# A change to a kernel

A Trainium2 kernel in Tile for eight cores. Each change is traced through the code before it is run; then its result is given, and at the end why.

## The inputs

From the reference program:

~~~python
kernel_name = 'mk_adj_resnorm_d2_adj_r2_a782b7'
_drawn_inputs = setup_float32
def setup_float32(seed: int=0):
    np.random.seed(seed)
    _w = jnp.asarray
    def _rec_inputs():
        import jax
        import jax.numpy as jnp
        _gk = jax.random.key(0)
        x = -0.0002928 + 1 * jax.random.normal(jax.random.fold_in(_gk, 1), (2048, 512), jnp.float32)
        _a = jax.random.bernoulli(jax.random.fold_in(_gk, 2), 0.00390625, (2048, 2048))
        _af = _a.astype(jnp.float32)
        adj = _af
        return (x, adj)
    x, adj = _rec_inputs()
    def _L0_gnn_setup():
        import jax, jax.numpy as jnp
        import numpy as np
        N = 2048
        D_IN = 512
        H = 16
        DH = D_IN // H
        ALPHA = 0.2
        MASK_VAL = -65500.0
        key = jax.random.key(0)
        ks = jax.random.split(key, 7)
        x = jax.random.normal(ks[0], (N, D_IN), dtype=jnp.float32)
        adj = jax.random.randint(ks[1], (N, N), 0, 2).astype(jnp.float32)
        s = 1.0 / np.sqrt(D_IN)
        W_seq = jax.random.normal(ks[2], (D_IN, D_IN), dtype=jnp.float32) * s
        a1 = jax.random.normal(ks[3], (DH,), dtype=jnp.float32) / np.sqrt(DH)
        a2 = jax.random.normal(ks[4], (DH,), dtype=jnp.float32) / np.sqrt(DH)
        W_out = jax.random.normal(ks[5], (D_IN, D_IN), dtype=jnp.float32) * s
        b_out = jax.random.normal(ks[6], (D_IN,), dtype=jnp.float32) * 0.01
        return {'x': x, 'adj': adj, 'W_seq': W_seq, 'a1': a1, 'a2': a2, 'W_out': W_out, 'b_out': b_out}
    _L0_gnn_all = _L0_gnn_setup()
    _L0_gnn_in = {k: v for k, v in _L0_gnn_all.items() if k in ('W_seq', 'a1', 'a2', 'W_out', 'b_out')}
    del _L0_gnn_all
    def _L1_gnn_setup():
        import jax, jax.numpy as jnp
        import numpy as np
        N = 4096
        D = 512
        def adjacent_mat(adj):
            adj = adj + jnp.eye(adj.shape[0], dtype=adj.dtype)
            deg = jnp.sum(adj, axis=1)
            dinv = jnp.where(deg > 0, deg ** (-0.5), 0.0).astype(adj.dtype)
            return dinv[:, None] * adj * dinv[None, :]
        key = jax.random.key(0)
        k1, k2 = jax.random.split(key)
        x = jax.random.normal(k1, (N, D), dtype=jnp.float32)
        Coefficient2 = 1e-08 * jnp.ones((N, N), dtype=jnp.float32)
        A = jax.random.uniform(k2, (N, N), dtype=jnp.float32)
        return {'x': x, 'Coefficient2': Coefficient2, 'A': A}
    _L1_gnn_all = _L1_gnn_setup()
    _L1_gnn_in = {k: v for k, v in _L1_gnn_all.items() if k in ()}
    del _L1_gnn_all
    return {'x': x, 'adj': adj, 'L0_gnn_W_seq': _L0_gnn_in['W_seq'], 'L0_gnn_a1': _L0_gnn_in['a1'], 'L0_gnn_a2': _L0_gnn_in['a2'], 'L0_gnn_W_out': _L0_gnn_in['W_out'], 'L0_gnn_b_out': _L0_gnn_in['b_out']}
def setup_float32(seed=0):
    import zlib
    import numpy as np
    out = dict(_drawn_inputs(seed))
    spreads = {}
    factors = {}
    for name, (base, spread) in spreads.items():
        noise = np.random.default_rng([zlib.crc32(name.encode()), seed]).standard_normal(out[name].shape)
        drawn = base * np.exp(spread * noise) if base else spread * noise
        out[name] = jnp.asarray(drawn.astype(out[name].dtype))
    for name, factor in factors.items():
        out[name] = (out[name] * factor).astype(out[name].dtype)
    return out
def setup_inputs():
    return {k: jnp.asarray(v).astype(jnp.bfloat16) for k, v in setup_float32(0).items()}
~~~

## The kernel

This version passes the check below.

~~~python
from contextlib import ExitStack
from concourse import mybir
import concourse.bass as bass
from concourse.masks import make_identity
from concourse.replica_groups import get_cc_xor_peer_info
BF = mybir.dt.bfloat16
F32 = mybir.dt.float32
ALU = mybir.AluOpType
ACTF = mybir.ActivationFunctionType
AX = mybir.AxisListType
N, D, H, DH = 2048, 512, 16, 32
R = 256
JT = 16
HE = 9
HA = H - HE
NP = 4
HV = DH + 1
VW = H * HV
HW = HE * HV + 1
FW = VW + 2 * H
GROUPS = [list(range(8))]
LN_EPS = 1e-5
CLAMP = 24.5
S2MAX = 30.0
FAR = 1048576.0
ITILES = ((0, 96), (96, 96), (192, 64))
NC = 4
CW = D // NC
def input_shard_spec():
    return {}
def kernel(tc, ins, outs):
    nc = tc.nc
    x_in, adj = ins["x"], ins["adj"]
    w_in, a1_in, a2_in = ins["L0_gnn_W_seq"], ins["L0_gnn_a1"], ins["L0_gnn_a2"]
    wo_in, b_in = ins["L0_gnn_W_out"], ins["L0_gnn_b_out"]
    out = outs[0]
    with ExitStack() as ctx:
        cst = ctx.enter_context(tc.tile_pool(name="cst", bufs=1))
        wk = ctx.enter_context(tc.tile_pool(name="wk", bufs=2))
        ps = ctx.enter_context(tc.tile_pool(name="ps", bufs=5, space=bass.MemoryType.PSUM))
        ap_ = ctx.enter_context(tc.tile_pool(name="ap_", bufs=1, space=bass.MemoryType.PSUM))
        sh = ctx.enter_context(tc.tile_pool(name="sh", bufs=1))
        big = ctx.enter_context(tc.tile_pool(name="big", bufs=2))
        ctx.enter_context(tc.manual_schedule())
        V, A, G, P = nc.vector, nc.scalar, nc.gpsimd, nc.tensor
        def bank(shape, dt, name):
            return ps.tile(shape, dt, name=name, tag="bank")
        def held(i, shape, dt, name):
            return ap_.tile(shape, dt, name=name, tag=f"att{i}")
        x_sb = cst.tile([128, 2, D], BF, name="x_sb")
        w_sb = cst.tile([128, 4, D], BF, name="w_sb")
        wo_sb = cst.tile([128, 4, D], BF, name="wo_sb")
        ar = cst.tile([128, 3, N], BF, name="ar")
        ac = cst.tile([128, JT, R], BF, name="ac")
        a12 = cst.tile([128, 2, DH], BF, name="a12")
        b_bc = cst.tile([128, D], BF, name="b_bc")
        A.dma_start(a12[:, 0, :], a1_in[:].partition_broadcast(128))
        A.dma_start(a12[:, 1, :], a2_in[:].partition_broadcast(128))
        for i in range(2):
            nc.sync.dma_start(w_sb[:, 2 * i:2 * i + 2], w_in.rearrange("(k p) f -> p k f", p=128)[:, 2 * i:2 * i + 2])
        pid = nc.sync.partition_id()
        nc.sync.dma_start(x_sb[:], x_in[bass.ds(pid * R, R), :].rearrange("(t p) f -> p t f", p=128))
        for q, (lo, n) in enumerate(ITILES):
            nc.sync.dma_start(ar[0:n, q, :], adj[bass.ds(pid * R + lo, n), :])
        zero = cst.tile([128, 512], BF, name="zero")
        V.memset(zero[:], 0.0)
        warm = bank([128, 512], F32, "warm")
        def keep_warm(n):
            for _ in range(n):
                P.matmul(warm[:], zero[:, 0:128], zero[:], start=True, stop=True)
        keep_warm(8)
        tiny = cst.tile([128, 1], F32, name="tiny")
        A.activation(tiny[:], zero[:, 0:1], ACTF.Exp)
        ident = cst.tile([128, 128], BF, name="ident")
        make_identity(nc, ident[:])
        ident2 = cst.tile([128, 128], BF, name="ident2")
        ones = cst.tile([128, 128], BF, name="ones")
        V.memset(ones[:], 1.0)
        mhalf = cst.tile([128, 2], F32, name="mhalf")
        V.memset(mhalf[:], -0.5)
        wa = cst.tile([128, 4, 112], BF, name="wa")
        V.memset(wa[:], 0.0)
        mr = sh.tile([128, 3, N], BF, name="mr", tag="b")
        V.memset(mr[64:96, 2, :], 0.0)
        V.tensor_scalar(out=ident2[:], in0=ident[:], scalar1=2.0, scalar2=None, op0=ALU.mult)
        dg = cst.tile([128, 3, HE, 96], BF, name="dg")
        G.memset(dg[64:96, 2], 0.0)
        G.memset(dg[96:112], -1.0)
        G.affine_select(out=dg[96:112].rearrange("p q h i -> p q h i"), in_=dg[96:112], compare_op=ALU.is_equal, fill=0.0, base=0,
                        pattern=[[0, 3], [-1, HE], [0, 96]], channel_multiplier=1)
        dm = cst.tile([128, DH], BF, name="dm")
        bm = cst.tile([128, 4], BF, name="bm")
        with nc.allow_low_precision("sums of an identity"):
            V.tensor_reduce(out=dm[:], in_=ident[:].rearrange("p (g d) -> p d g", d=DH), axis=AX.X, op=ALU.add)
            V.tensor_reduce(out=bm[:], in_=ident[:].rearrange("p (g d) -> p g d", d=DH), axis=AX.X, op=ALU.add)
        ad = cst.tile([128, 2, DH], BF, name="ad")
        V.tensor_tensor(out=ad[:], in0=a12[:], in1=dm[:].unsqueeze(1).to_broadcast([128, 2, DH]), op=ALU.mult)
        acol = cst.tile([128, 2], F32, name="acol")
        V.tensor_reduce(out=acol[:], in_=ad[:], axis=AX.X, op=ALU.add)
        blk = cst.tile([128, 2, 4], BF, name="blk")
        V.tensor_tensor(out=blk[:], in0=acol[:].unsqueeze(2).to_broadcast([128, 2, 4]), in1=bm[:].unsqueeze(1).to_broadcast([128, 2, 4]), op=ALU.mult)
        wT = cst.tile([128, 4, D], BF, name="wT")
        pw = [bank([128, 2, D], BF, f"pw{i}") for i in range(2)]
        for k in range(4):
            for c in range(4):
                P.transpose(pw[c // 2][:, c % 2, k * 128:(k + 1) * 128], w_sb[:, k, c * 128:(c + 1) * 128], ident[:])
        A.copy(wT[:, 0:2], pw[0][:])
        V.tensor_copy(wT[:, 2:4], pw[1][:])
        xT = cst.tile([128, 4, R], BF, name="xT")
        px = bank([128, 2, 4, 128], BF, "px")
        for t in range(2):
            for k in range(4):
                P.transpose(px[:, t, k, :], x_sb[:, t, k * 128:(k + 1) * 128], ident[:])
        for t in range(2):
            V.tensor_copy(xT[:, :, t * 128:(t + 1) * 128], px[:, t])
        pwa = bank([128, 4, 4, 2, 4], F32, "pwa")
        for k in range(4):
            for c in range(4):
                P.matmul(pwa[:, k, c], wT[:, c, k * 128:(k + 1) * 128], blk[:], start=True, stop=True, skip_group_check=True)
        V.tensor_copy(wa[:, :, 96:112].rearrange("p k (c g) -> p k c g", g=4), pwa[:, :, :, 1, :])
        s1w = cst.tile([128, 4, H], BF, name="s1w")
        A.copy(s1w[:].rearrange("p k (c g) -> p k c g", g=4), pwa[:, :, :, 0, :])
        A.copy(wa[:, :, 0:HA], s1w[:, :, HE:H])
        A.copy(wa[:, :, HA:H], s1w[:, :, 0:HE])
        seq = [held(t, [128, D], F32, f"seq{t}") for t in range(2)]
        sc = held(2, [128, 2, H], F32, "sc")
        def project(t):
            for k in range(4):
                P.matmul(seq[t][:], xT[:, k, t * 128:(t + 1) * 128], w_sb[:, k, :], start=(k == 0), stop=(k == 3))
        project(0)
        for t in range(2):
            for k in range(4):
                P.matmul(sc[:, t, :], xT[:, k, t * 128:(t + 1) * 128], wa[:, k, 96:112], start=(k == 0), stop=(k == 3), skip_group_check=True)
        sT_ps = bank([112, R], F32, "sT_ps")
        for k in range(4):
            P.matmul(sT_ps[:], wa[:, k, :], xT[:, k, :], start=(k == 0), stop=(k == 3))
        pc = bank([128, 3, HE], F32, "pc")
        for q, (lo, n) in enumerate(ITILES):
            for k in range(4):
                P.matmul(pc[0:n, q, :], xT[:, k, lo:lo + n], wa[:, k, HA:H], start=(k == 0), stop=(k == 3), skip_group_check=True)
        project(1)
        rm = cst.tile([128, 3], F32, name="rm")
        V.memset(rm[:], 1.0)
        rd_ = cst.tile([128, 3, 96], BF, name="rd_")
        ec = cst.tile([128, 3, HE], F32, name="ec")
        eb = cst.tile([128, 3, HE], BF, name="eb")
        def row_max(q):
            n = ITILES[q][1]
            V.tensor_scalar(out=mr[0:n, q, :], in0=ar[0:n, q, :], scalar1=-3e38, scalar2=None, op0=ALU.max, op1=ALU.max, accum_out=rm[0:n, q:q + 1])
        def row_mask(q):
            n = ITILES[q][1]
            V.tensor_scalar(out=mr[0:n, q, :], in0=ar[0:n, q, :], scalar1=rm[0:n, q:q + 1], scalar2=None, op0=ALU.is_equal)
        arT = cst.tile([128, JT, R], BF, name="arT")
        mT = cst.tile([128, JT, R], BF, name="mT")
        rmb = cst.tile([128, R], BF, name="rmb")
        ebc = cst.tile([128, HA, R], BF, name="ebc")
        def transpose_group(j4):
            pm = bank([128, 4, R], BF, "pm")
            for q, (lo, n) in enumerate(ITILES):
                for g in range(4):
                    jb = j4 * 4 + g
                    P.transpose(pm[:, g, lo:lo + n], ar[0:n, q, jb * 128:(jb + 1) * 128], ident[0:n, 0:n])
            A.copy(arT[:, j4 * 4:j4 * 4 + 4, :], pm[:])
        def mask_group(j4):
            V.tensor_tensor(out=mT[:, j4 * 4:j4 * 4 + 4, :], in0=arT[:, j4 * 4:j4 * 4 + 4, :], in1=rmb[:].unsqueeze(1).to_broadcast([128, 4, R]), op=ALU.is_equal)
        row_max(0)
        rT = cst.tile([128, R], BF, name="rT")
        s1c = cst.tile([HA, R], F32, name="s1c")
        eT = cst.tile([HA, R], BF, name="eT")
        mine_f = cst.tile([128, 2, FW // 2], F32, name="mine_f")
        every_f = sh.tile([128, 2, 8, FW // 2], F32, name="every_f", tag="a")
        mine = mine_f[:].bitcast(BF)
        every = every_f[:].bitcast(BF)
        mv = mine[:, :, 0:VW].rearrange("p t (h c) -> p t h c", c=HV)
        e1 = cst.tile([128, 2, H], F32, name="e1")
        rb = cst.tile([128, 2, H], BF, name="rb")
        mine2 = cst.tile([128, 2, HW], BF, name="mine2")
        every2 = cst.tile([128, 2, 8, HW], BF, name="every2")
        s2m = cst.tile([128, 2], F32, name="s2m")
        s2q = cst.tile([128, H], F32, name="s2q")
        less = cst.tile([1, 1], BF, name="less")
        V.memset(less[:], -float(N))
        with tc.collective(replica_groups=GROUPS, shared_outs=[mr[96:112, q] for q in range(3)] + [t_[:, t] for t_ in (every_f, every2) for t in range(2)], sems=5) as cc:
            A.activation(e1[:], sc[:], ACTF.Exp)
            A.activation(rT[96:112], sT_ps[96:112], ACTF.Exp, scale=-0.8)
            rinc = 0
            for q in range(3):
                rinc += cc.remote_dma_broadcast_einops(mr[96:112, q].rearrange("p (r i) -> p r i", r=8), rT[96:112], remote_sem=cc.sems[2], repeat="R p f -> S p R f")
            cc.wait_inc(cc.sems[2], rinc, acquire=[mr[96:112, q] for q in range(3)])
            A.activation(rb[:], sc[:], ACTF.Exp, scale=-0.8)
            A.copy(mine_f[:, :, VW // 2:], rb[:])
            A.copy(mv[:, :, :, DH:HV], e1[:].unsqueeze(3))
            V.tensor_scalar(out=s1c[:], in0=sT_ps[0:HA], scalar1=0.8, scalar2=CLAMP, op0=ALU.mult, op1=ALU.min)
            for q, (lo, n) in enumerate(ITILES):
                V.tensor_scalar(out=ec[0:n, q], in0=pc[0:n, q, :], scalar1=0.8, scalar2=CLAMP, op0=ALU.mult, op1=ALU.min)
            for q, (lo, n) in enumerate(ITILES):
                A.activation(eb[0:n, q], ec[0:n, q], ACTF.Exp)
            A.activation(eT[:], s1c[:], ACTF.Exp)
            for t in range(2):
                V.tensor_tensor(out=mv[:, t, :, 0:DH], in0=seq[t][:].rearrange("p (h d) -> p h d", d=DH),
                                in1=e1[:, t].unsqueeze(2).to_broadcast([128, H, DH]), op=ALU.mult)
                inc = cc.remote_dma_broadcast_einops(every_f[:, t], mine_f[:, t], remote_sem=cc.sems[t], repeat="R p f -> S p R f")
                cc.wait_inc(cc.sems[t], inc, acquire=[every_f[:, t]])
                if t == 0:
                    row_max(1)
            for q, (lo, n) in enumerate(ITILES):
                G.affine_select(out=dg[0:n, q, :, 0:n], in_=eb[0:n, q].unsqueeze(2).to_broadcast([n, HE, n]), compare_op=ALU.is_equal,
                                fill=0.0, base=0, pattern=[[0, HE], [-1, n]], channel_multiplier=1)
            for t in range(2):
                A.activation(s2q[:], sc[:, t, :], ACTF.Square, accum_out=s2m[:, t:t + 1])
            G.tensor_scalar(out=s2m[:], in0=s2m[:], scalar1=S2MAX * S2MAX, scalar2=FAR, op0=ALU.is_gt, op1=ALU.mult)
            G.tensor_scalar(out=mine2[:, :, HE * HV:], in0=s2m[:].unsqueeze(2).to_broadcast([128, 2, HW - HE * HV]), scalar1=1.0, scalar2=None, op0=ALU.add)
            for t in range(2):
                G.tensor_tensor(out=mine2[:, t, 0:HE * HV].rearrange("p (h c) -> p h c", c=HV), in0=mv[:, t, 0:HE, :], in1=rb[:, t, 0:HE].unsqueeze(2).to_broadcast([128, HE, HV]), op=ALU.mult)
                inc = cc.remote_dma_broadcast_einops(every2[:, t], mine2[:, t], remote_sem=cc.sems[3 + t], repeat="R p f -> S p R f")
                cc.wait_inc(cc.sems[3 + t], inc, acquire=[every2[:, t]])
        row_max(2)
        row_mask(0)
        row_mask(1)
        row_mask(2)
        att = [held(i, [128, 512], F32, f"att{i}") for i in range(3)]
        transpose_group(0)
        for h in range(0, HA, 2):
            w = min(2, HA - h)
            pe = bank([128, 2, R], F32, "pe")
            for g in range(w):
                P.matmul(pe[:, g, :], ident[0:HA, h + g:h + g + 1].to_broadcast([HA, 128]), eT[:], start=True, stop=True)
            A.copy(ebc[:, h:h + w, :], pe[:, 0:w, :])
        for q, (lo, n) in enumerate(ITILES):
            A.activation(rd_[0:n, q, 0:n], ident[0:n, 0:n], ACTF.Copy, scale=rm[0:n, q:q + 1])
        for i in range(3):
            P.matmul(att[i][:], ident[:], zero[:], start=True, stop=False, skip_group_check=True)
        def spread_max():
            prm = bank([128, R], F32, "prm")
            for q, (lo, n) in enumerate(ITILES):
                P.matmul(prm[:, lo:lo + n], ones[0:n, :], rd_[0:n, q, 0:n], start=True, stop=True, skip_group_check=True)
            V.tensor_copy(rmb[:], prm[:])
            mask_group(0)
        def acc(t, h):
            p = h + HA - 1 if h < HE else h - HE
            return att[t][:, p * HV:(p + 1) * HV] if h < 15 else att[2][:, t * HV:(t + 1) * HV]
        pp = [None] * JT
        LATE = [[], [], [0], [1], [2, 3]] + [[s - 1] for s in range(5, JT - 1)] + [[JT - 2, JT - 1]]
        def where(s):
            t_, r_ = s // 8, s % 8
            return t_, r_, 2 * r_ + t_
        def masks(s, q):
            lo, n = ITILES[q]
            jb = where(s)[2]
            cuts = (0, 5, HE) if n == 96 else (0, 8, HE)
            for h0, h1 in zip(cuts, cuts[1:]):
                pm = bank([128, 512], F32, "pmask")
                P.matmul(pm[:, 0:(h1 - h0) * n], mr[0:112, q, jb * 128:(jb + 1) * 128], dg[0:112, q, h0:h1, 0:n], start=True, stop=True)
                A.activation(pp[s][:, h0:h1, lo:lo + n], pm[:, 0:(h1 - h0) * n].rearrange("p (h i) -> p h i", i=n), ACTF.Relu)
        def others(s):
            t_, r_, jb = where(s)
            u = big.tile([128, HA, R], BF, name="u")
            cut = H - (2 if s in (0, JT - 1) else NP)
            for h in list(range(cut, H)) + list(range(HE, cut)):
                V.tensor_scalar(out=u[:, h - HE, :], in0=ebc[:, h - HE, :], scalar1=every_f[:, t_, r_, VW // 2 + h:VW // 2 + h + 1], scalar2=None, op0=ALU.max)
            for lo, hi, eng in ((cut, H, G), (HE, cut, V)):
                eng.tensor_tensor(out=pp[s][:, lo:hi, :], in0=u[:, lo - HE:hi - HE, :],
                                  in1=mT[:, jb, :].unsqueeze(1).to_broadcast([128, hi - lo, R]), op=ALU.mult)
        def av(s, t, heads):
            t_, r_, jb = where(s)
            for h in heads:
                P.matmul(acc(t, h), pp[s][:, h, t * 128:(t + 1) * 128], every[:, t_, r_, h * HV:(h + 1) * HV], start=False, stop=(s == JT - 1), skip_group_check=True)
        def av2(s, t):
            P.matmul(att[t][:, (HA - 1) * HV:15 * HV + 1], mT[:, where(s)[2], t * 128:(t + 1) * 128], every2[:, s // 8, s % 8, 0:HE * HV + 1], start=False, stop=False, skip_group_check=True)
        sT = ac
        far = cst.tile([128, 1], F32, name="far")
        far_s = cst.tile([128, 3], BF, name="far_s")
        small = cst.tile([1, R], BF, name="small")
        flag = cst.tile([1, 1], mybir.dt.int32, name="flag")
        pf = []
        def far_rows():
            V.tensor_tensor(out=small[:], in0=rmb[0:1, :], in1=rmb[0:1, :], op=ALU.mult)
            V.tensor_scalar(out=small[:], in0=small[:], scalar1=0.25, scalar2=None, op0=ALU.is_lt)
            for t in range(2):
                P.matmul(att[t][:, 15 * HV:15 * HV + 1], small[:, t * 128:(t + 1) * 128], less[:], start=False, stop=False, skip_group_check=True)
            V.tensor_reduce(out=far[:], in_=every2[:, :, :, HE * HV:HE * HV + 1], axis=AX.XYZ, op=ALU.max)
            V.tensor_scalar(out=far_s[:, 2:3], in0=far[:], scalar1=2.0, scalar2=None, op0=ALU.is_gt)
        def far_b():
            for t in range(2):
                V.tensor_scalar(out=far_s[:, t:t + 1], in0=att[t][:, 15 * HV:15 * HV + 1], scalar1=-0.5, scalar2=None, op0=ALU.is_lt)
        def far_c():
            pf.append(bank([1, 1], F32, "pf"))
            for i in range(3):
                P.matmul(pf[0][:], far_s[:, i:i + 1], ones[:, 0:1], start=(i == 0), stop=(i == 2))
        def sym(j0, j1, eng):
            eng.tensor_tensor(out=sT[:, j0:j1], in0=arT[:, j0:j1], in1=ac[:, j0:j1], op=ALU.add)
        pp[0] = big.tile([128, H, R], BF, name="p")
        masks(0, 0)
        masks(0, 1)
        spread_max()
        masks(0, 2)
        others(0)
        transpose_group(1)
        pp[1] = big.tile([128, H, R], BF, name="p")
        masks(1, 0)
        masks(1, 1)
        for s in range(JT):
            if 0 < s < JT - 1:
                pp[s + 1] = big.tile([128, H, R], BF, name="p")
                masks(s + 1, 0)
            if s == JT - 1:
                for t in range(2):
                    for sl in LATE[s]:
                        av2(sl, t)
                far_b()
                far_c()
                V.tensor_copy(flag[:], pf[0][:])
            for t in range(2):
                av(s, t, range(HE, H))
            if 0 < s < JT - 1:
                masks(s + 1, 1)
            for t in range(2):
                if t == 1 and s + 1 < JT:
                    masks(s + 1, 2)
                for sl in LATE[s] if s < JT - 1 else []:
                    av2(sl, t)
                av(s, t, range(HE))
            if s in (0, 1):
                transpose_group(2 + s)
            if s + 1 < JT:
                others(s + 1)
            if s == 2:
                V.memset(ac[0:1, 0, 0:2], 0.0)
                nc.sync.dma_start(ac[:], adj[:, bass.ds(pid * R, R)].rearrange("(k p) i -> p k i", p=128))
                for dst, src, n in ((0, HE * DH, (15 - HE) * DH), ((15 - HE) * DH, 0, HE * DH), (15 * DH, 15 * DH, DH)):
                    while n:
                        m = min(n, 128 - dst % 128)
                        nc.sync.dma_start(wo_sb[dst % 128:dst % 128 + m, dst // 128, :], wo_in[src:src + m, :])
                        dst, src, n = dst + m, src + m, n - m
                nc.sync.dma_start(b_bc[:], b_in[:].partition_broadcast(128))
            if s in (0, 2, 4):
                mask_group(1 + s // 2)
            if s == JT - 2:
                far_rows()
            if s in (6, 8, 10, 12):
                sym(2 * s - 12, 2 * s - 8, V)
        nfar = nc.values_load(flag[0:1, 0:1], min_val=0, max_val=1024)
        hb = cst.tile([128, 2, D], BF, name="hb")
        hT = cst.tile([128, 4, R], BF, name="hT")
        with tc.If(nfar > 0):
            vall = every_f[:].bitcast(BF).rearrange("p t r f -> p (t r f)")[:, 0:JT * VW].rearrange("p (j h c) -> p j h c", h=H, c=HV)
            s2T = every2[:].bitcast(F32).rearrange("p t r f -> p (t r f)")[0:H, 0:N]
            e = mr[:].bitcast(F32).rearrange("p q f -> p (q f)")[:, 0:N]
            am = ar[:].bitcast(F32).rearrange("p q f -> p (q f)")[:, 0:N]
            ad_n = ar[:].rearrange("p q f -> p (q f)")[:, 2 * N:3 * N]
            pn, pT = pp[JT - 1][:].rearrange("p h i -> p (h i)")[:, 0:N], pp[JT - 1][:].rearrange("p h i -> p (h i)")[:, N:2 * N].rearrange("p (j i) -> p j i", i=128)
            nd = cst.tile([128, 2 * H, HV], F32, name="nd")
            xb, xbT = hb[:, 0], hT[:, :, 0:128]
            s1s = cst.tile([128, 2 * H], F32, name="s1s")
            idf = cst.tile([H, H], F32, name="idf")
            sel = cst.tile([H, 128], F32, name="sel")
            mx = cst.tile([128, 1], F32, name="mx")
            V.tensor_copy(idf[:], ident[0:H, 0:H])
            V.memset(vall[:, :, :, DH:HV], 1.0)
            ps1 = bank([128, 2, H], F32, "ps1")
            for t in range(2):
                for k in range(4):
                    P.matmul(ps1[:, t, :], xT[:, k, t * 128:(t + 1) * 128], s1w[:, k, :], start=(k == 0), stop=(k == 3), skip_group_check=True)
            V.tensor_copy(s1s[:], ps1[:].rearrange("p t h -> p (t h)"))
            with tc.For_i(0, JT, 1) as j:
                nc.sync.dma_start(xb, x_in[bass.ds(j * 128, 128), :])
                pxb = bank([128, 4, 128], BF, "pxb")
                for k in range(4):
                    P.transpose(pxb[:, k, :], xb[:, k * 128:(k + 1) * 128], ident[:])
                V.tensor_copy(xbT, pxb[:])
                pv = bank([128, D], F32, "pv")
                ps2 = bank([H, 128], F32, "ps2")
                for k in range(4):
                    P.matmul(pv[:], xbT[:, k, :], w_sb[:, k, :], start=(k == 0), stop=(k == 3))
                for k in range(4):
                    P.matmul(ps2[:], wa[:, k, 96:112], xbT[:, k, :], start=(k == 0), stop=(k == 3))
                V.tensor_copy(vall[:, bass.ds(j, 1), :, 0:DH], pv[:].rearrange("p (o h d) -> p o h d", o=1, d=DH))
                V.tensor_copy(s2T[:, bass.ds(j * 128, 128)], ps2[:])
            with tc.For_i(0, 2, 1) as t:
                nc.sync.dma_start(ad_n, adj[bass.ds(pid * R + t * 128, 128), :])
                V.tensor_scalar(out=am, in0=ad_n, scalar1=1.0, scalar2=65500.0, op0=ALU.subtract, op1=ALU.mult)
                with tc.For_i(0, H, 1) as h:
                    V.tensor_copy(sel[:], idf[:, bass.ds(h, 1)].to_broadcast([H, 128]))
                    for c in range(4):
                        pe = bank([128, 512], F32, "pe")
                        P.matmul(pe[:], sel[:], s2T[:, c * 512:(c + 1) * 512], start=True, stop=True)
                        V.tensor_scalar(out=e[:, c * 512:(c + 1) * 512], in0=pe[:], scalar1=s1s[:, bass.ds(t * H + h, 1)], scalar2=None, op0=ALU.add)
                    V.scalar_tensor_tensor(out=e, in0=e, scalar=0.2, in1=e, op0=ALU.mult, op1=ALU.max)
                    V.tensor_tensor(out=e, in0=e, in1=am, op=ALU.add)
                    V.tensor_reduce(out=mx[:], in_=e, axis=AX.X, op=ALU.max)
                    V.tensor_scalar(out=mx[:], in0=mx[:], scalar1=-1.0, scalar2=None, op0=ALU.mult)
                    A.activation(pn, e, ACTF.Exp, bias=mx[:])
                    for g in range(2):
                        ppT = bank([128, 8, 128], BF, "ppT")
                        for i in range(8):
                            P.transpose(ppT[:, i, :], pn[:, (8 * g + i) * 128:(8 * g + i + 1) * 128], ident[:])
                        V.tensor_copy(pT[:, 8 * g:8 * g + 8, :], ppT[:])
                    po = bank([128, HV], F32, "po")
                    for jb in range(JT):
                        P.matmul(po[:], pT[:, jb, :], vall[:, jb, bass.ds(h, 1), :].rearrange("p o c -> p (o c)"), start=(jb == 0), stop=(jb == JT - 1))
                    V.tensor_copy(nd[:, bass.ds(t * H + h, 1), :], po[:].unsqueeze(1))
            for t in range(2):
                for h0, n, dst in ((HE, 15 - HE, att[t][:, 0:(15 - HE) * HV]), (0, HE, att[t][:, (15 - HE) * HV:15 * HV]), (15, 1, att[2][:, t * HV:(t + 1) * HV])):
                    V.tensor_copy(dst.rearrange("p (h c) -> p h c", c=HV), nd[:, t * H + h0:t * H + h0 + n, :])
        dgr = bank([128, 2], F32, "dgr")
        def degree(t):
            for jb in range(JT):
                P.matmul(dgr[:, t:t + 1], sT[:, jb, t * 128:(t + 1) * 128], ones[:, 0:1], start=(jb == 0), stop=(jb == JT - 1), skip_group_check=True)
        def norm_stats(st):
            mv_ = wk.tile([128, 2], F32, name="mv_")
            V.bn_aggr(out=mv_[:], in_=st[:].rearrange("p c s -> p (c s)"))
            rstd = wk.tile([128, 1], F32, name="rstd")
            rs = wk.tile([128, 1], F32, name="rs")
            V.tensor_scalar(out=rs[:], in0=mv_[:, 1:2], scalar1=LN_EPS, scalar2=None, op0=ALU.add)
            G.tensor_tensor(out=rstd[:], in0=rs[:], in1=mhalf[:, 0:1], op=ALU.pow)
            return mv_[:, 0:1], rstd[:]
        xs = cst.tile([128, 2, D], BF, name="xs")
        deg = cst.tile([128, 2], F32, name="deg")
        pos = cst.tile([128, 2], F32, name="pos")
        dinv = cst.tile([128, 2], F32, name="dinv")
        hdinv = cst.tile([128, 2], F32, name="hdinv")
        ph = [bank([128, 4, 128], BF, f"ph{t}") for t in range(2)]
        ys = [[bank([128, 256], F32, f"y0{c}") for c in range(2)], None]
        recs = [wk.tile([128, 15], F32, name="rec") for _ in range(2)]
        rec2 = wk.tile([128, 2], F32, name="rec2")
        hv = [att[t][:, 0:15 * HV].rearrange("p (h c) -> p h c", c=HV) for t in range(2)]
        hv2 = att[2][:, 0:2 * HV].rearrange("p (t c) -> p t c", c=HV)
        for t in range(2):
            V.reciprocal(recs[t][:].unsqueeze(2), hv[t][:, :, DH:HV])
            if t == 0:
                V.reciprocal(rec2[:].unsqueeze(2), hv2[:, :, DH:HV])
            V.tensor_tensor(out=hb[:, t, 0:15 * DH].rearrange("p (h d) -> p h d", d=DH), in0=hv[t][:, :, 0:DH],
                            in1=recs[t][:].unsqueeze(2).to_broadcast([128, 15, DH]), op=ALU.mult)
            if t == 0:
                V.tensor_tensor(out=hb[:, :, 15 * DH:D], in0=hv2[:, :, 0:DH], in1=rec2[:].unsqueeze(2).to_broadcast([128, 2, DH]), op=ALU.mult)
        def hidden_t(t):
            for k in range(4):
                P.transpose(ph[t][:, k, :], hb[:, t, k * 128:(k + 1) * 128], ident[:])
            A.copy(hT[:, :, t * 128:(t + 1) * 128], ph[t][:])
        HALF = (slice(0, 256), slice(256, 512))
        def bias(t):
            for c, f in enumerate(HALF):
                P.matmul(ys[t][c][:], ident[:], b_bc[:, f], start=True, stop=False)
        def project_out(t):
            for c, f in enumerate(HALF):
                for k in range(4):
                    P.matmul(ys[t][c][:], hT[:, k, t * 128:(t + 1) * 128], wo_sb[:, k, f], start=False, stop=(k == 3))
        bias(0)
        degree(0)
        degree(1)
        hidden_t(0)
        hidden_t(1)
        project_out(0)
        ys[1] = [held(c, [128, 256], F32, f"y1{c}") for c in range(2)]
        bias(1)
        project_out(1)
        V.tensor_scalar(out=deg[:], in0=dgr[:], scalar1=0.5, scalar2=1.0, op0=ALU.mult, op1=ALU.add)
        V.tensor_scalar(out=pos[:], in0=deg[:], scalar1=0.0, scalar2=None, op0=ALU.is_gt)
        V.tensor_scalar(out=deg[:], in0=deg[:], scalar1=1e-30, scalar2=None, op0=ALU.max)
        G.tensor_tensor(out=dinv[:], in0=deg[:], in1=mhalf[:], op=ALU.pow)
        warm = bank([128, 512], F32, "warm2")
        keep_warm(12)
        zp = [bank([128, D], F32, f"zp{it}") for it in range(2)]
        for it in range(2):
            P.matmul(zp[it][:], ident[:], zero[:], start=True, stop=False, skip_group_check=True)
        xa = sh.tile([128, 2, 8, D], BF, name="xa", tag="a")
        qq = [wk.tile([128, D], F32, name="qq") for _ in range(2)]
        tn = [wk.tile([128, D], F32, name="tn") for _ in range(2)]
        x1 = cst.tile([128, 2, D], BF, name="x1")
        xd = cst.tile([128, 2, D], BF, name="xd")
        stat = [None, None]
        def elu_exp(t):
            for c, f in enumerate(HALF):
                A.activation(tn[t][:, f], ys[t][c][:], ACTF.Exp)
        def elu_max(t):
            for c, f in enumerate(HALF):
                V.scalar_tensor_tensor(out=qq[t][:, f], in0=ys[t][c][:], scalar=0.0, in1=x_sb[:, t, f], op0=ALU.max, op1=ALU.add)
        def elu_min(t):
            st = wk.tile([128, 2, 6], F32, name="st")
            for f in HALF:
                V.scalar_tensor_tensor(out=qq[t][:, f], in0=tn[t][:, f], scalar=1.0, in1=qq[t][:, f], op0=ALU.min, op1=ALU.add)
            for c, f in enumerate(HALF):
                V.bn_stats(out=st[:, c], in_=qq[t][:, f])
            stat[t] = norm_stats(st)
        def centre(t):
            nb = wk.tile([128, 1], F32, name="nb")
            V.tensor_scalar(out=tn[t][:], in0=qq[t][:], scalar1=stat[t][0], scalar2=dinv[:, t:t + 1], op0=ALU.subtract, op1=ALU.mult)
            return nb
        with tc.collective(replica_groups=GROUPS, shared_outs=[xa[:, t, :, f] for t in range(2) for f in HALF], sems=4) as cc:
            def send(t):
                for c, f in enumerate(HALF):
                    V.tensor_scalar(out=xs[:, t, f], in0=tn[t][:, f], scalar1=stat[t][1], scalar2=None, op0=ALU.mult)
                    inc = cc.remote_dma_broadcast_einops(xa[:, t, :, f], xs[:, t, f], remote_sem=cc.sems[2 * t + c], repeat="R p f -> S p R f")
                    cc.wait_inc(cc.sems[2 * t + c], inc, acquire=[xa[:, t, :, f]])
            def first_norm(t, nb):
                V.scalar_tensor_tensor(out=nb[:], in0=stat[t][0], scalar=-1.0, in1=stat[t][1], op0=ALU.mult, op1=ALU.mult)
                A.activation(x1[:, t, :], qq[t][:], ACTF.Identity, bias=nb[:], scale=stat[t][1])
            for t in range(2):
                elu_exp(t)
            V.tensor_tensor(out=dinv[:], in0=dinv[:], in1=pos[:], op=ALU.mult)
            V.tensor_scalar(out=hdinv[:], in0=dinv[:], scalar1=0.5, scalar2=None, op0=ALU.mult)
            elu_max(0)
            elu_min(0)
            nb = centre(0)
            send(0)
            elu_max(1)
            elu_min(1)
            first_norm(0, nb)
            nb = centre(1)
            send(1)
            first_norm(1, nb)
        for t in range(2):
            V.tensor_scalar(out=xd[:, t, :], in0=xs[:, t, :], scalar1=dinv[:, t:t + 1], scalar2=None, op0=ALU.mult)
        z = cst.tile([128, NC, 2, CW], BF, name="z")
        za = sh.tile([128, NC, 8, 2, CW], BF, name="za", tag="b")
        def gemm1(t, it, f, last):
            for r in range(8):
                P.matmul(zp[it][:, f], sT[:, 2 * r + t, it * 128:(it + 1) * 128], xa[:, t, r, f], start=False, stop=(last and r == 7), skip_group_check=True)
        yps = [[held(0, [128, 256], F32, "yp00"), held(1, [128, 256], F32, "yp01")], [held(2, [128, 256], F32, "yp10"), bank([128, 256], F32, "yp11")]]
        def residual(t):
            for c, f in enumerate(HALF):
                P.matmul(yps[t][c][:], ident[:], x1[:, t, f], start=True, stop=False, skip_group_check=True)
        residual(0)
        for f in HALF:
            for it in range(2):
                gemm1(0, it, f, False)
        residual(1)
        with tc.collective(replica_groups=GROUPS, shared_outs=[za[:, c] for c in range(NC)], sems=NC) as cc:
            for c in range(NC):
                f = slice(c * CW, (c + 1) * CW)
                for it in range(2):
                    gemm1(1, it, f, True)
                    V.scalar_tensor_tensor(out=z[:, c, it, :], in0=zp[it][:, f], scalar=hdinv[:, it:it + 1], in1=xd[:, it, f], op0=ALU.mult, op1=ALU.add)
                inc = cc.remote_dma_broadcast_einops(za[:, c], z[:, c], remote_sem=cc.sems[c], repeat="R p t f -> S p R t f")
                cc.wait_inc(cc.sems[c], inc, acquire=[za[:, c]])
        o = cst.tile([128, 2, D], BF, name="o")
        oa = sh.tile([128, 2, 8, D], BF, name="oa", tag="a")
        def gemm2(t, c):
            f = slice(c % 2 * CW, (c % 2 + 1) * CW)
            for jb in range(JT):
                P.matmul(yps[t][c // 2][:, f], arT[:, jb, t * 128:(t + 1) * 128], za[:, c, jb // 2, jb % 2, :],
                         start=False, stop=(jb == JT - 1), skip_group_check=True)
        ov = out.rearrange("(r t p) f -> p t r f", t=2, p=128)
        PIECES = ((slice(0, D),), HALF)
        with tc.collective(replica_groups=GROUPS, shared_outs=[oa[:, t, :, f] for t in range(2) for f in PIECES[t]], sems=3) as cc:
            sts = [wk.tile([128, 2, 6], F32, name="st") for _ in range(2)]
            def second_norm(t):
                mean, rstd = norm_stats(sts[t])
                for c, f in enumerate(HALF):
                    V.tensor_scalar(out=o[:, t, f], in0=yps[t][c][:], scalar1=mean, scalar2=rstd, op0=ALU.subtract, op1=ALU.mult)
                for arm in tc.SwitchCoreId([mybir.EngineType.Pool], n=128):
                    rank = arm.logical % 8
                    if not rank and not t:
                        cc.wait_entry_barrier(synchronizes=[oa[:, u, :, f] for u in range(2) for f in PIECES[u]])
                    for c, f in enumerate(PIECES[t]):
                        sem = cc.sems[t + c]
                        if rank:
                            to = get_cc_xor_peer_info(arm.logical, rank, node_id_4=arm.node_id_4)
                            cc.remote_dma(oa[:, t, rank, f], o[:, t, f], remote_sem=sem, pid=to.peer_pid,
                                          routing_id=to.peer_routing_id, dma_engine_mask=to.peer_dma_mask)
                        else:
                            inc = sum(bin(get_cc_xor_peer_info(arm.logical + k, k, node_id_4=arm.node_id_4).peer_dma_mask).count("1") for k in range(1, 8))
                            cc.wait_inc(sem, inc, acquire=[oa[:, t, :, f]])
            for t, c in ((0, 0), (0, 1), (1, 0), (0, 2), (0, 3), (1, 1), (1, 2), (1, 3)):
                gemm2(t, c)
                if c % 2:
                    V.bn_stats(out=sts[t][:, c // 2], in_=yps[t][c // 2][:])
                if c == 3:
                    second_norm(t)
            with tc.If(pid < 1):
                for t in range(2):
                    nc.sync.dma_start(ov[:, t, 0], o[:, t])
                    for f in PIECES[t]:
                        nc.sync.dma_start(ov[:, t, 1:, f], oa[:, t, 1:, f])
~~~

## The check

Each version is built for the chip and then run in the instruction-level simulator with its race detector on. The run must end, and the outputs must be finite and agree with the reference within bounds. A version can fail by a data race, a semaphore race, a deadlock, NaN or inf, wrong values, a read of memory that it has not written, or a refusal by the build. The simulator fills memory that was never written with NaN and refuses most reads of bytes that still belong to an earlier tile. Tile gives a tile its slot at its first write; tiles of one tag take their slots in the order in which the code first writes them, while other ready work may be reordered; a deadlock over slots is found when the kernel is built. The race detector takes semaphore waits and drains, with what follows from them, as order. Queue order serves between TensorE's matmuls and transposes, except in the row-tile case below; on another engine it does not order a compute instruction's write after an earlier compute instruction's read, whatever the distance. It also counts as data races, when nothing orders them, two engines on one PSUM bank and 32-partition quadrant, reads included; two matmuls from different row tiles of one tiling mode into one bank and quadrant; and two Pool instructions in which different Q7 cores both read or both write the same 16 partitions, the cores being counted from each operand's start partition. A wait on an engine's compute instruction covers its earlier compute instructions. Most reads of SBUF or PSUM bytes last written under another tensor's name are refused, padding included.

## Change 1, to the kernel above

~~~diff
--- before.py
+++ after.py
@@ -339,6 +339,12 @@
                 far_rows()
             if s in (6, 8, 10, 12):
                 sym(2 * s - 12, 2 * s - 8, V)
+        dgr = att[2][:, 128:130]
+        def degree(t):
+            for jb in range(JT):
+                P.matmul(dgr[:, t:t + 1], sT[:, jb, t * 128:(t + 1) * 128], ones[:, 0:1], start=(jb == 0), stop=(jb == JT - 1), skip_group_check=True)
+        for t in range(2):
+            degree(t)
         nfar = nc.values_load(flag[0:1, 0:1], min_val=0, max_val=1024)
         hb = cst.tile([128, 2, D], BF, name="hb")
         hT = cst.tile([128, 4, R], BF, name="hT")
@@ -402,10 +408,6 @@
             for t in range(2):
                 for h0, n, dst in ((HE, 15 - HE, att[t][:, 0:(15 - HE) * HV]), (0, HE, att[t][:, (15 - HE) * HV:15 * HV]), (15, 1, att[2][:, t * HV:(t + 1) * HV])):
                     V.tensor_copy(dst.rearrange("p (h c) -> p h c", c=HV), nd[:, t * H + h0:t * H + h0 + n, :])
-        dgr = bank([128, 2], F32, "dgr")
-        def degree(t):
-            for jb in range(JT):
-                P.matmul(dgr[:, t:t + 1], sT[:, jb, t * 128:(t + 1) * 128], ones[:, 0:1], start=(jb == 0), stop=(jb == JT - 1), skip_group_check=True)
         def norm_stats(st):
             mv_ = wk.tile([128, 2], F32, name="mv_")
             V.bn_aggr(out=mv_[:], in_=st[:].rearrange("p c s -> p (c s)"))
@@ -446,20 +448,18 @@
                 for k in range(4):
                     P.matmul(ys[t][c][:], hT[:, k, t * 128:(t + 1) * 128], wo_sb[:, k, f], start=False, stop=(k == 3))
         bias(0)
-        degree(0)
-        degree(1)
         hidden_t(0)
+        ys[1] = [held(c, [128, 256], F32, f"y1{c}") for c in range(2)]
         hidden_t(1)
         project_out(0)
-        ys[1] = [held(c, [128, 256], F32, f"y1{c}") for c in range(2)]
         bias(1)
         project_out(1)
-        V.tensor_scalar(out=deg[:], in0=dgr[:], scalar1=0.5, scalar2=1.0, op0=ALU.mult, op1=ALU.add)
+        V.tensor_scalar(out=deg[:], in0=dgr, scalar1=0.5, scalar2=1.0, op0=ALU.mult, op1=ALU.add)
         V.tensor_scalar(out=pos[:], in0=deg[:], scalar1=0.0, scalar2=None, op0=ALU.is_gt)
         V.tensor_scalar(out=deg[:], in0=deg[:], scalar1=1e-30, scalar2=None, op0=ALU.max)
         G.tensor_tensor(out=dinv[:], in0=deg[:], in1=mhalf[:], op=ALU.pow)
         warm = bank([128, 512], F32, "warm2")
-        keep_warm(12)
+        keep_warm(16)
         zp = [bank([128, D], F32, f"zp{it}") for it in range(2)]
         for it in range(2):
             P.matmul(zp[it][:], ident[:], zero[:], start=True, stop=False, skip_group_check=True)
@@ -503,9 +503,9 @@
             elu_min(0)
             nb = centre(0)
             send(0)
+            first_norm(0, nb)
             elu_max(1)
             elu_min(1)
-            first_norm(0, nb)
             nb = centre(1)
             send(1)
             first_norm(1, nb)
@@ -541,19 +541,21 @@
                 P.matmul(yps[t][c // 2][:, f], arT[:, jb, t * 128:(t + 1) * 128], za[:, c, jb // 2, jb % 2, :],
                          start=False, stop=(jb == JT - 1), skip_group_check=True)
         ov = out.rearrange("(r t p) f -> p t r f", t=2, p=128)
-        PIECES = ((slice(0, D),), HALF)
-        with tc.collective(replica_groups=GROUPS, shared_outs=[oa[:, t, :, f] for t in range(2) for f in PIECES[t]], sems=3) as cc:
+        PIECES = (HALF, HALF)
+        with tc.collective(replica_groups=GROUPS, shared_outs=[oa[:, t, :, f] for t in range(2) for f in PIECES[t]], sems=4) as cc:
             sts = [wk.tile([128, 2, 6], F32, name="st") for _ in range(2)]
             def second_norm(t):
                 mean, rstd = norm_stats(sts[t])
                 for c, f in enumerate(HALF):
-                    V.tensor_scalar(out=o[:, t, f], in0=yps[t][c][:], scalar1=mean, scalar2=rstd, op0=ALU.subtract, op1=ALU.mult)
+                    V.tensor_scalar(out=qq[t][:, f], in0=yps[t][c][:], scalar1=mean, scalar2=None, op0=ALU.subtract)
+                V.tensor_scalar(out=o[:, t, HALF[0]], in0=qq[t][:, HALF[0]], scalar1=rstd, scalar2=None, op0=ALU.mult)
+                A.activation(o[:, t, HALF[1]], qq[t][:, HALF[1]], ACTF.Copy, scale=rstd)
                 for arm in tc.SwitchCoreId([mybir.EngineType.Pool], n=128):
                     rank = arm.logical % 8
                     if not rank and not t:
                         cc.wait_entry_barrier(synchronizes=[oa[:, u, :, f] for u in range(2) for f in PIECES[u]])
                     for c, f in enumerate(PIECES[t]):
-                        sem = cc.sems[t + c]
+                        sem = cc.sems[2 * t + c]
                         if rank:
                             to = get_cc_xor_peer_info(arm.logical, rank, node_id_4=arm.node_id_4)
                             cc.remote_dma(oa[:, t, rank, f], o[:, t, f], remote_sem=sem, pid=to.peer_pid,
@@ -561,7 +563,7 @@
                         else:
                             inc = sum(bin(get_cc_xor_peer_info(arm.logical + k, k, node_id_4=arm.node_id_4).peer_dma_mask).count("1") for k in range(1, 8))
                             cc.wait_inc(sem, inc, acquire=[oa[:, t, :, f]])
-            for t, c in ((0, 0), (0, 1), (1, 0), (0, 2), (0, 3), (1, 1), (1, 2), (1, 3)):
+            for t, c in ((0, 0), (0, 1), (0, 2), (0, 3), (1, 0), (1, 1), (1, 2), (1, 3)):
                 gemm2(t, c)
                 if c % 2:
                     V.bn_stats(out=sts[t][:, c // 2], in_=yps[t][c // 2][:])
~~~

### Trace

1. The diff, in order.
 - Hunk 1: `dgr` becomes `att[2][:, 128:130]`, and both `degree` calls move ahead of `values_load` and the `tc.If`.
 - Hunk 2: the `bank` tile `dgr` goes away.
 - Hunk 3: the old `degree` calls are removed. The `ys[1]` `held` calls move before `hidden_t(1)`. `in0=dgr` drops its `[:]`. `keep_warm` goes from 12 to 16.
 - Hunk 4: `first_norm(0, nb)` moves ahead of `elu_max(1)`.
 - Hunk 5: `PIECES` becomes `(HALF, HALF)` and sems go from 3 to 4. `second_norm` passes through `qq[t]`, with ScalarE writing the second half of `o`. The semaphore index becomes `2 * t + c`.
 - Hunk 6: the `gemm2` order becomes all of t=0, then all of t=1.

2. Columns of `att[2]`. `acc(t, 15)` gives `att[2][:, t*33:(t+1)*33]`, so columns 0 to 65 are used. `av2` and the `less` matmuls go only to `att[0]` and `att[1]`. Columns 128 and 129 hold zeros from the opening `P.matmul(att[i][:], ident[:], zero[:], start=True, ...)` and are otherwise unused. They lie within 512 fp32, one bank.

3. Does `start=True` in `degree` harm head 15? The Trainium skill's PSUM page says the first-matmul flag clears the written bits of the whole 2 KiB bank over the written quadrants, but not the data. A sum still open there would lose its partial. The last addition to columns 0 to 65 is `av(15, t, range(HE, H))` in the s=15 trip, written before `degree(0)` on the same engine, and TensorE matmuls complete in program order. `manual_schedule` is entered, and `sc` and `pc` already need TensorE's written order for successive groups at different columns of one bank. Nothing accumulates into columns 0 to 65 afterwards, so the cleared bits are never consulted for them.

4. The two degree groups. `degree(0)`: jb=0 clears and overwrites column 128, and jb=1..15 add. `degree(1)`: jb=0 clears the bank's bits and overwrites column 129. Column 128 is complete by then and keeps its data. Its operand `sT` is `ac`, summed by `sym` at s=6 (blocks 0:4), 8 (4:8), 10 (8:12) and 12 (12:16). All 16 blocks are therefore written, and `ones` dates from the start.

5. Does the `tc.If` body destroy the new location or its operand? It rewrites `every_f`, `every2`, `mr`, `ar`, `pp[15]`, `hb` and `hT`, and copies `nd` into `att[2][:, t*HV:(t+1)*HV]`, columns 0 to 65. It touches neither columns 128:130 nor `ac`. Those vector copies share a bank with the `degree` matmuls. Both are accesses of one tile, `att[2]`, and Tile serialises any same-bank pair of two engines within a tensor. The same holds for the `hv2` reads after the If and for the `deg` read.

6. Operand form: `att[2][:, 128:130]` is already an access pattern, sliced again by `dgr[:, t:t + 1]` and passed bare as `in0=dgr`. `mine` is likewise a pattern that gets sliced. VectorE reading fp32 PSUM with a single tensor input is legal.

7. Slots of tag `att`. `ys[1]` needs `att0` and `att1`, whose last readers are the `hb` multiplies and reciprocals, all written earlier. Moving the `tile()` call changes nothing, since the slot is taken at the first write in `bias(1)`. `att2` is now held until `V.tensor_scalar(out=deg[:], in0=dgr, ...)`. Its next tenant is `yp10`, first written in `residual(1)`, much later. No cycle arises.

8. Slots of tag `bank`, five. First writes run y00, y01, ph0, ph1, warm2, then zp0, zp1 and yp11. The last three can take the slots of tiles whose use has ended: ph0 and ph1 after the `A.copy` calls, and warm2 after its matmuls. With one tile fewer than before, pressure falls. `keep_warm(16)` only repeats a closed start/stop matmul.

9. `first_norm(0, nb)` earlier. It reads `stat[0]`, set in `elu_min(0)`, and `qq[0]`, finished there. `nb` has two buffers, and the tile from `centre(1)` takes the second at its first write, in `first_norm(1, nb)`. It writes `x1[:, 0]`, read only by `residual(0)`. ScalarE has already been given both `elu_exp` calls, so `elu_min(1)` does not wait behind a stalled ScalarE instruction.

10. `second_norm` through `qq[t]`. No further `qq` tile is ever allocated, so both buffers stay valid. The earlier reader, the `x1` activation on ScalarE, is ordered before the new vector write by Tile's tracking. VectorE writes both halves of fp32 `qq[t]`, then half 0 of `o`. ScalarE reads half 1 with `scale=rstd`, a [128, 1] fp32 pattern, the same form as the `rd_` activation. The result is still (y − mean)·rstd, and each `o` half has one writer.

11. Semaphores in the last collective. The indices are 0 and 1 for t=0, 2 and 3 for t=1, so four distinct ones match `sems=4`. Each receives one send per rank 1..7, and rank 0 waits for the summed mask count for that one piece. Two pieces never share a counter. `shared_outs` and the entry barrier both iterate `PIECES`, so all four slices are covered.

12. Could Pool on rank 0 block itself? It may sit at the t=0 waits before the `pow` of `norm_stats` for t=1. The other ranks' t=0 sends need only their own `o` and the entry barrier, which rank 0 meets before those waits at t=0. No rank needs rank 0's t=1 result, so this ends.

13. The final loads. `for f in PIECES[t]` issues two DMAs per t covering 0:256 and 256:512 of ranks 1..7. Rank 0's rows come from `o`. Every output row is written, and unreceived row 0 of `oa` is never read.

14. The `gemm2` order. Each `yps[t][c // 2]` gets its even c and then its odd c before `bn_stats`; at c=3 both `sts[t]` halves exist. `gemm2` uses `start=False` on bits set by `residual`, and no start intervenes in those banks. While `second_norm(0)` reads yp00 and yp01, TensorE works in yp10 and yp11, which are different banks.

15. Weighing. The riskiest new access is the flagged start of `degree` in the bank holding head 15's sums. It is closed by its place after the s=15 `av` calls and by data surviving a bit clear. Tile's same-bank ordering covers the other engines. No fault was found on the printed lines, so the forecast is that this version passes.

Verdict before the run: it passes the check (chance of passing: 88 in 100).

### Result

The version passed the check.

## Why change 1 passed

A near version deadlocked:

~~~text
concourse.bass_interp.DeadlockException: Deadlock detected!
Tile ps1_1516 (needed by I-1508, BassTileConditionalBlock from kernel.py::351) is waiting for a slot of tag 'bank' of pool 'ps' (bufs=5); only 1 of that tag's slots is held (by dgr_1459), but this control-flow block can't start until as many are free as its body uses.
If the tiles on a line above must be live at the same time, raise bufs= for their tag or give some of them another tag.
Core 0, ins I-1657, InstReciprocal from kernel.py::431 deadlocked waiting for instruction I-1640, InstTensorCopy from kernel.py::410 to complete in instruction I-1657
[cut]
~~~

From that version to this one:

~~~diff
--- before.py
+++ after.py
@@ -340,5 +340,5 @@
             if s in (6, 8, 10, 12):
                 sym(2 * s - 12, 2 * s - 8, V)
-        dgr = bank([128, 2], F32, "dgr")
+        dgr = att[2][:, 128:130]
         def degree(t):
             for jb in range(JT):
@@ -455,5 +455,5 @@
         bias(1)
         project_out(1)
-        V.tensor_scalar(out=deg[:], in0=dgr[:], scalar1=0.5, scalar2=1.0, op0=ALU.mult, op1=ALU.add)
+        V.tensor_scalar(out=deg[:], in0=dgr, scalar1=0.5, scalar2=1.0, op0=ALU.mult, op1=ALU.add)
         V.tensor_scalar(out=pos[:], in0=deg[:], scalar1=0.0, scalar2=None, op0=ALU.is_gt)
         V.tensor_scalar(out=deg[:], in0=deg[:], scalar1=1e-30, scalar2=None, op0=ALU.max)
~~~

The easiest place to break was where the degree sums live while `with tc.If(nfar > 0)` runs. `degree` is now called before the If, and its result is read after it by `V.tensor_scalar(out=deg[:], in0=dgr, ...)`, so the sums stay live across the whole block. The near version kept them in `bank([128, 2], F32, "dgr")`. Its message says that `dgr_1459` held one slot of tag `bank` (bufs=5) and that the block cannot start until as many slots are free as its body uses. The body writes `ps1`, `pxb`, `pv`, `ps2`, `pe`, `ppT` and `po` under that tag. The reader that would free `dgr` stands after the If, and `InstReciprocal` was waiting for an `InstTensorCopy` that is likely the `nd` copy at the end of the If. That rule comes from the message.

`dgr = att[2][:, 128:130]` takes no `bank` slot. It lies in a tile that is held across the If anyway, because `hv2` reads it afterwards. The columns are free: head 15 ends at column 65. The `start=True` of `degree` clears written bits but not data, as the Trainium skill's PSUM page states, and head 15's last `av` comes earlier on TensorE.

The trace in hindsight. The forecast was right. Steps 2 to 5 decided it: free columns, cleared bits without lost data, and an If that leaves columns 128:130 alone. Step 8 counted `bank` slots only after the If and said "pressure falls"; it never asked which slots the If body needs, though the removed `dgr` bank tile was the key. Step 12 is false in "It may sit at the t=0 waits" on Pool: `cc.wait_inc(sem, inc, acquire=[oa[:, t, :, f]])` without `block_collective=True` executes nothing and holds no engine; later accesses of `oa` wait, here the output DMAs. The result settles the bank sharing, the early `first_norm` and the four semaphores as far as the simulator goes; the chip was not run.

To carry over. When a PSUM result is computed before a Tile `If` and read after it, check whether its tile holds a slot of a tag that the If body also uses for other tiles, since the block starts only when all the slots its body needs, apart from those its own tiles already hold, are free.
